# A change to a kernel

A Trainium2 kernel in raw Bass. Each change is traced through the code before it is run; then its result is given, and at the end why.

## The inputs

From the reference program:

~~~python
kernel_name = 'mk_adj_resnorm_d1_adj_r2_e5d22d'
_drawn_inputs = setup_inputs
def setup_inputs(seed: int=0):
    np.random.seed(seed)
    _w = jnp.asarray
    def _rec_inputs():
        import jax
        import jax.numpy as jnp
        _gk = jax.random.key(seed)
        x = 0.0002141 + 1 * jax.random.normal(jax.random.fold_in(_gk, 1), (128, 64, 384), jnp.float32)
        _a = jax.random.bernoulli(jax.random.fold_in(_gk, 2), 0.125, (128, 64, 64))
        _a = jnp.logical_or(_a, jnp.swapaxes(_a, -1, -2))
        _a = jnp.logical_or(_a, jnp.eye(64, dtype=bool))
        adj = _a.astype(jnp.int32)
        return (x, adj)
    x, adj = _rec_inputs()
    def _L0_gnn_setup():
        import jax, jax.numpy as jnp
        import numpy as np
        B, S, HID, DEP, DS, NTYPES = (8, 128, 384, 64, 384, 45)
        NEG = -1000000000.0
        key = jax.random.key(seed)
        ks = jax.random.split(key, 10)
        sc = lambda fan_in: 1.0 / np.sqrt(fan_in)
        return {'h': jax.random.normal(ks[0], (B, S, HID), dtype=jnp.float32), 'dep_type_matrix': jax.random.randint(ks[1], (B, S, S), 0, NTYPES), 'dep_emb_table': jax.random.normal(ks[2], (NTYPES, DEP), dtype=jnp.float32), 'W1_w': jax.random.normal(ks[3], (HID + DEP, DS), dtype=jnp.float32) * sc(HID + DEP), 'W1_b': jnp.zeros((DS,), dtype=jnp.float32), 'W2_w': jax.random.normal(ks[4], (HID + DEP, DS), dtype=jnp.float32) * sc(HID + DEP), 'W2_b': jnp.zeros((DS,), dtype=jnp.float32), 'gcn_w': jax.random.normal(ks[5], (HID, HID), dtype=jnp.float32) * sc(HID), 'gcn_b': jnp.zeros((HID,), dtype=jnp.float32), 'Wo_w': jax.random.normal(ks[6], (DS, HID), dtype=jnp.float32) * sc(DS), 'Wo_b': jnp.zeros((HID,), dtype=jnp.float32)}
    _L0_gnn_all = _L0_gnn_setup()
    _L0_gnn_in = {k: v for k, v in _L0_gnn_all.items() if k in ('dep_emb_table', 'W1_w', 'W1_b', 'W2_w', 'W2_b', 'gcn_w', 'gcn_b', 'Wo_w', 'Wo_b')}
    del _L0_gnn_all
    return {'x': x, 'adj': adj, 'L0_gnn_dep_emb_table': _L0_gnn_in['dep_emb_table'], 'L0_gnn_W1_w': _L0_gnn_in['W1_w'], 'L0_gnn_W1_b': _L0_gnn_in['W1_b'], 'L0_gnn_W2_w': _L0_gnn_in['W2_w'], 'L0_gnn_W2_b': _L0_gnn_in['W2_b'], 'L0_gnn_gcn_w': _L0_gnn_in['gcn_w'], 'L0_gnn_gcn_b': _L0_gnn_in['gcn_b'], 'L0_gnn_Wo_w': _L0_gnn_in['Wo_w'], 'L0_gnn_Wo_b': _L0_gnn_in['Wo_b']}
def setup_inputs(seed=0):
    import zlib
    import numpy as np
    out = dict(_drawn_inputs(seed))
    spreads = {'L0_gnn_W1_b': (0.0, 0.1),
     'L0_gnn_W2_b': (0.0, 0.1),
     'L0_gnn_gcn_b': (0.0, 0.1),
     'L0_gnn_Wo_b': (0.0, 0.1)}
    factors = {}
    for name, (base, spread) in spreads.items():
        noise = np.random.default_rng([zlib.crc32(name.encode()), seed]).standard_normal(out[name].shape)
        drawn = base * np.exp(spread * noise) if base else spread * noise
        out[name] = jnp.asarray(drawn.astype(out[name].dtype))
    for name, factor in factors.items():
        out[name] = (out[name] * factor).astype(out[name].dtype)
    return out
~~~

## The kernel

This version passes the check below. Parts that the changes do not touch are left out, as marked.

~~~python
from contextlib import ExitStack
import concourse.bass as bass
from concourse import mybir
F32 = mybir.dt.float32
F32R = mybir.dt.float32r
I32 = mybir.dt.int32
ALU = mybir.AluOpType
ACT = mybir.ActivationFunctionType
AX_X = mybir.AxisListType.X
AX_XY = mybir.AxisListType.XY
# ... lines 11 to 16 stand in the diff
    EDIM, NTYPES = edge.shape[0], edge.shape[1] - 2 * HID
    C = HID // P
    PAIRS = 4
    GT = PAIRS * P
    GROUPS = TOKENS // GT
    HALVES = PAIRS // 2
    HW = HID + 2
    assert 2 * NODES == P and GROUPS % 2 == 0 and GROUPS >= 4
    x_rows = x.rearrange("b n d -> (b n) d").rearrange("(g q p) d -> g p q d", q=PAIRS, p=P)
    out_rows = out.rearrange("b n d -> (b n) d").rearrange("(g q p) d -> g p q d", q=PAIRS, p=P)
    xt_cols = x_t.rearrange("(c p) (g t) -> g p c t", p=P, t=GT)
# ... lines 28 to 33 left out
    with ExitStack() as ctx:
        def sb(name, shape, dt=F32):
            return ctx.enter_context(nc.sbuf_tensor(name, shape, dt))
        def sem(name):
            return ctx.enter_context(nc.semaphore(name))
        ident = sb("ident", [P, P])
        w1t_sb = sb("w1t_sb", [P, C, HID])
        w2t_sb = sb("w2t_sb", [P, C, HID + 1])
        edge_sb = sb("edge_sb", [EDIM, NTYPES + 2 * HID])
        emb_sb = edge_sb[:, 0:NTYPES]
        w1e_sb = edge_sb[:, NTYPES:NTYPES + HID]
        w2e_sb = edge_sb[:, NTYPES + HID:NTYPES + 2 * HID]
        bias_sb = sb("bias_sb", [P, 3 * C])
        b1_sb, b2_sb, gb_sb = (bias_sb[:, n * C:(n + 1) * C] for n in range(3))
        wob_sb = sb("wob_sb", [P, HID])
        gcn_sb = sb("gcn_sb", [P, C, HID])
        wo_sb = sb("wo_sb", [P, C, HID])
        c1_sb = sb("c1_sb", [P, C])
        r_sb = sb("r_sb", [P, C])
        k_sb = sb("k_sb", [P, 1])
        m_hi = sb("m_hi", [P, C, HID], F32R)
        m_lo = sb("m_lo", [P, C, HID], F32R)
        gcn_hi = sb("gcn_hi", [P, C, HW], F32R)
        gcn_lo = sb("gcn_lo", [P, C, HW], F32R)
        wo_hi = sb("wo_hi", [P, C, HID], F32R)
        wo_lo = sb("wo_lo", [P, C, HID], F32R)
        xt_sb = sb("xt_sb", [P, 2, C, GT])
        xt_hi = sb("xt_hi", [P, 2, C, GT], F32R)
        xt_lo = sb("xt_lo", [P, 2, C, GT], F32R)
        x_sb = sb("x_sb", [P, 2, PAIRS, HID])
        adj_sb = sb("adj_sb", [P, 2, PAIRS, NODES], I32)
        neg_sb = sb("neg_sb", [P, 2, PAIRS, NODES])
        gt_sb = sb("gt_sb", [P, C, GT])
        hg_sb = sb("hg_sb", [P, 2, PAIRS, HID + 1])
# ... lines 68 to 73 left out
        attn = sb("attn", [P, PAIRS, P])
        at_sb = sb("at_sb", [P, GT])
        hs_sb = sb("hs_sb", [P, C, GT])
        hs_hi = sb("hs_hi", [P, C, GT], F32R)
        hs_lo = sb("hs_lo", [P, C, GT], F32R)
        y_sb = sb("y_sb", [P, 2, PAIRS, HID])
# ... lines 80 to 85 left out
        adj_max = sb("adj_max", [P, PAIRS, NODES], I32)
        row_max = sb("row_max", [P, 1])
# ... lines 88 to 103 left out
        bank = [ctx.enter_context(nc.psum_tensor(f"bank{i}", [P, 512], F32)) for i in range(8)]
        PROJ_BANK = bank[0:3]
        VALUE_BANK = [bank[0], bank[1], bank[3], bank[2]]
        OUT_BANK = bank[3:7]
        MIX_BANK = bank[4:7]
        score = bank[7]
        M_BANK = bank[4:7]
        edge_loaded = sem("edge_loaded")
        bias_loaded = sem("bias_loaded")
        w12_loaded = [sem(f"w12_loaded{c}") for c in range(C)]
# ... lines 114 to 119 stand in the diff
        stored = [sem(f"stored{i}") for i in range(2)]
        max_zero = sem("max_zero")
        adjmax = sem("adjmax")
        rowmax_ready = sem("rowmax_ready")
        rowmax_mm = sem("rowmax_mm")
        allmax_ready = sem("allmax_ready")
        general_ready = sem("general_ready")
# ... lines 127 to 134 stand in the diff
        rk_mm = sem("rk_mm")
        rk_ready = sem("rk_ready")
        gcn_hi_ready = sem("gcn_hi_ready")
        gcn_lo_ready = sem("gcn_lo_ready")
        wo_hi_ready = sem("wo_hi_ready")
        wo_lo_ready = sem("wo_lo_ready")
        xhi = sem("xhi")
        xlo = sem("xlo")
        negm = sem("negm")
        xb = sem("xb")
        proj_mm = sem("proj_mm")
        gt_ready = sem("gt_ready")
        score_mm = sem("score_mm")
        value_mm = sem("value_mm")
        hg_ready = sem("hg_ready")
# ... lines 150 to 156 left out
        hsr = sem("hsr")
        hshi = sem("hshi")
        hslo = sem("hslo")
        hslo1 = sem("hslo1")
        out_mm = sem("out_mm")
        added = sem("added")
        statd = sem("statd")
        aggrd = sem("aggrd")
        veps_ready = sem("veps_ready")
        rstd_ready = sem("rstd_ready")
        y_ready = sem("y_ready")
# ... lines 168 to 199 left out
        def f32(ap):
            return ap.bitcast(F32)
        def run(eng, body):
            body(0, 0, True, False)
            with eng.Fori(0, (GROUPS - 2) // 2) as i:
                body(2 * i + 1, 1, False, False)
                body(2 * i + 2, 0, False, False)
# ... lines 207 to 212 stand in the diff
            for slot in range(2):
                sp.sem_inc(stored[slot], 1)
            sp.dma_start(edge_sb[:], edge).then_inc(edge_loaded, 16)
# ... lines 216 to 223 stand in the diff
            sp.dma_start(wo_sb[:], wo_w.rearrange("(c p) n -> p c n", p=P)).then_inc(wo_loaded, 16)
            sp.dma_start(adj_sb[:, 1], adj_rows[1]).then_inc(adj_loaded[1], 16)
            sp.dma_start(x_sb[:, 0], x_rows[0]).then_inc(x_loaded[0], 16)
            def store(g, slot, h):
                qs = slice(2 * h, 2 * h + 2)
                sp.wait_ge(y_ready, HALVES * g + h + 1)
                sp.dma_start(out_rows[g][:, qs], y_sb[:, slot, qs]).then_inc(stored[slot], 16)
            sp.dma_start(x_sb[:, 1], x_rows[1]).then_inc(x_loaded[1], 16)
            with sp.Fori(0, (GROUPS - 2) // 2) as i:
                for par in (1, 0):
                    g = 2 * i + 2 - par
                    sp.wait_ge(score_mm, g)
                    sp.wait_ge(xlo, g)
                    sp.dma_start(xt_sb[:, 1 - par], xt_cols[g + 1]).then_inc(xt_loaded[1 - par], 16)
                    sp.wait_ge(masked, 3 * g)
                    sp.wait_ge(adjmax, g)
                    sp.dma_start(adj_sb[:, 1 - par], adj_rows[g + 1]).then_inc(adj_loaded[1 - par], 16)
                    sp.wait_ge(added, PAIRS * g)
# ... lines 242 to 253 stand in the diff
                    sp.wait_ge(pair_stored, 1 + 16 * n)
                    sp.dma_start(xt_sb[:, 0, :, 0:P], xt_pair[n]).then_inc(pair_xt_loaded, 16)
                    sp.dma_start(x_sb[:, 0, 0, :], x_pair[n]).then_inc(pair_x_loaded, 16)
                    sp.dma_start(adj_sb[:, 0, 0, :], adj_pair[n]).then_inc(pair_adj_loaded, 16)
                    sp.dma_start(adj_sb[:, 1, 0, :], adjt_pair[n]).then_inc(pair_adj_loaded, 16)
                    sp.wait_ge(pair_y_ready, n + 1)
                    sp.dma_start(out_pair[n], y_sb[:, 0, 0, :]).then_inc(pair_stored, 16)
                sp.wait_ge(pair_stored, 1 + 16 * (TOKENS // P))
        @block.tensor
        def _(pe):
            def three(acc, a_hi, a_lo, b_hi, b_lo, first, last):
# ... lines 265 to 274 stand in the diff
                                   xt_hi[:, par, c, :], xt_lo[:, par, c, :], c == 0, c == C - 1)
                    mm.then_inc(proj_mm, 1)
            def score_stage(g, par):
                pe.wait_ge(gt_ready, C * (g + 1))
                if not (isinstance(g, int) and g == 0):
                    pe.wait_ge(at_ready, g)
                for q in range(PAIRS):
                    for c in range(C):
                        for h in range(2):
                            ts = slice(q * P + h * NODES, q * P + (h + 1) * NODES)
                            mm = pe.matmul(score[h * NODES:(h + 1) * NODES, ts], gt_sb[:, c, ts],
# ... lines 286 to 297 stand in the diff
                               gcn_hi[:, c, :], gcn_lo[:, c, :], c == 0, c == C - 1)
                mm.then_inc(value_mm, 1)
            def turn(g):
                pe.wait_ge(normed, 2 * (g + 1))
                for q in range(PAIRS):
                    mm = pe.transpose(score[:, q * P:(q + 1) * P], attn[:, q, :], ident[:])
                mm.then_inc(turn_mm, 1)
            def mix(g, par):
                pe.wait_ge(at_ready, g + 1)
                pe.wait_ge(hg_ready, PAIRS * (g + 1))
                for f in range(C):
                    if not (isinstance(g, int) and g == 0):
                        pe.wait_ge(added, PAIRS * (g - 1) + f + 2)
                    for q in range(PAIRS):
                        ts = slice(q * P, (q + 1) * P)
# ... lines 313 to 339 stand in the diff
                    mm = pe.matmul(M_BANK[d][:, 0:HID + 1], w1t_sb[:, c, d * P:(d + 1) * P], w2t_sb[:, c, :],
                                   start=(c == 0), stop=(c == C - 1))
                    if c == C - 1:
                        mm.then_inc(m_mm, 1)
            for d in range(C):
                for c in range(C):
                    pe.matmul(score[:, d:d + 1], w2t_sb[:, c, d * P:(d + 1) * P], c1_sb[:, c:c + 1],
                              start=(c == 0), stop=(c == C - 1))
            for c in range(C):
                mm = pe.matmul(score[:, C:C + 1], c1_sb[:, c:c + 1].to_broadcast([P, P]),
                               w2t_sb[:, c, HID:HID + 1], start=(c == 0), stop=(c == C - 1))
            mm.then_inc(rk_mm, 1)
            pe.wait_ge(gcn_lo_ready, 1 + C)
# ... lines 353 to 386 stand in the diff
                                       start=True, stop=True)
                mm.then_inc(c_all_mm, 1)
                pe.wait_ge(c_all_ready, 1)
                pe.wait_ge(c12_ready, 1)
                for n, (w, c_all) in enumerate(((w1t_sb, c2_all), (w2t_sb, c1_all))):
                    for f in range(C):
                        for c in range(C):
                            pe.matmul(bank[2 + n][:, f * NTYPES:(f + 1) * NTYPES], w[:, c, f * P:(f + 1) * P],
                                      c_all[:, c, :], start=(c == 0), stop=(c == C - 1))
                for c in range(C):
                    mm = pe.matmul(bank[4][:, 0:NTYPES], ones[:].to_broadcast([P, P]), c12_all[:, c, :],
                                   start=(c == 0), stop=(c == C - 1))
                mm.then_inc(tables_mm, 1)
                pe.wait_ge(tables_ready, 1)
                with pe.Fori(0, TOKENS // P) as n:
                    pe.wait_ge(pair_xt_loaded, 16 * (n + 1))
                    for f in range(C):
                        for c in range(C):
                            for part in (m_hi, m_lo):
                                pe.matmul(bank[0][:, f * P:(f + 1) * P], f32(part[:, c, f * P:(f + 1) * P]),
                                          xt_sb[:, 0, c, 0:P], start=(c == 0 and part is m_hi),
                                          stop=(c == C - 1 and part is m_lo))
                    for acc, table in ((bank[1][:, 0:HID], gcn_sb), (bank[2][:, 0:NTYPES], u_all),
                                       (bank[3][:, 0:NTYPES], r_all)):
                        for c in range(C):
                            mm = pe.matmul(acc, xt_sb[:, 0, c, 0:P], table[:, c, :], start=(c == 0), stop=(c == C - 1))
                    mm.then_inc(pair_x_mm, 1)
                    pe.wait_ge(pair_x_ready, n + 1)
                    for c in range(C):
                        pe.matmul(score[:, 0:P], gt_sb[:, c, 0:P], xt_sb[:, 0, c, 0:P], start=(c == 0), stop=False)
                    pe.wait_ge(pair_pick, 6 * n + 3)
                    pe.matmul(score[:, 0:P], pick_r[:], ident[:], start=False, stop=True).then_inc(pair_score_mm, 1)
                    pe.wait_ge(pair_attn, n + 1)
                    pe.transpose(score[:, P:2 * P], attn[:, 0, :], ident[:]).then_inc(pair_turn_mm, 1)
                    pe.wait_ge(pair_at_ready, n + 1)
                    for f in range(C):
                        mm = pe.matmul(bank[4][:, f * P:(f + 1) * P], hg_sb[:, 0, 0, f * P:(f + 1) * P],
                                       at_sb[:, 0:P], start=True, stop=True)
                    mm.then_inc(pair_mix_mm, 1)
                    pe.wait_ge(pair_hs_ready, n + 1)
                    for c in range(C):
                        mm = pe.matmul(bank[5][:, 0:HID], hs_sb[:, c, 0:P], wo_sb[:, c, :],
                                       start=(c == 0), stop=(c == C - 1))
                    mm.then_inc(pair_out_mm, 1)
        @block.scalar
        def _(act):
            act.dma_start(bias_sb[:], biases).then_inc(bias_loaded, 16)
# ... lines 434 to 442 stand in the diff
            for d in range(C):
                act.wait_ge(gcn_lo_ready, d + 2)
                act.copy(m_hi[:, d, :], M_BANK[d][:, 0:HID]).then_inc(m_hi_ready, 1)
            split_x(1, 1)
            act.wait_ge(wo_loaded, 16)
# ... lines 448 to 458 stand in the diff
                for q in range(PAIRS):
                    a = act.activation(prob[:, q, :], rel[:, q, :], ACT.Exp, bias=nmax[:, q:q + 1],
                                       accum_out=psum_row[:, q:q + 1])
                a.then_inc(expd, 1)
                act.wait_ge(turn_mm, g + 1)
                act.copy(at_sb[:], score[:, 0:GT]).then_inc(at_ready, 1)
                for f in range(C):
# ... lines 466 to 471 stand in the diff
                    act.wait_ge(pair_rel, 5 * (n + 1))
                    act.activation(prob[:, 0, :], rel[:, 0, :], ACT.Exp, bias=nmax[:, 0:1],
                                   accum_out=psum_row[:, 0:1]).then_inc(pair_exp, 1)
                    act.wait_ge(pair_turn_mm, n + 1)
                    act.copy(at_sb[:, 0:P], score[:, P:2 * P]).then_inc(pair_at_ready, 1)
                    act.wait_ge(pair_mix_mm, n + 1)
                    for f in range(C):
                        a = act.activation(hs_sb[:, f, 0:P], bank[4][:, f * P:(f + 1) * P], ACT.Relu,
                                           bias=gb_sb[:, f:f + 1])
                    a.then_inc(pair_hs_ready, 1)
        @block.vector
        def _(dve):
            def value_out(g, slot, q):
                dve.wait_ge(value_mm, PAIRS * g + q + 1)
                dve.tensor_copy(hg_sb[:, slot, q, :], VALUE_BANK[q][:, 0:HID + 1]).then_inc(hg_ready, 1)
            def residual(g, slot, q):
                if q == 0:
                    dve.wait_ge(xb, g + 1)
                    dve.wait_ge(stored[slot], 1 + 16 * HALVES * half(g, slot))
                dve.wait_ge(out_mm, PAIRS * g + q + 1)
                dve.tensor_tensor(y_sb[:, slot, q, :], OUT_BANK[q][:, 0:HID], x_sb[:, slot, q, :],
# ... lines 493 to 514 stand in the diff
            for d in range(C):
# ... lines 516 to 521 stand in the diff
                                  ALU.subtract).then_inc(m_lo_ready, 1)
            dve.wait_ge(rk_mm, 1)
            dve.tensor_copy(k_sb[:], score[:, C:C + 1])
            dve.tensor_copy(r_sb[:], score[:, 0:C]).then_inc(rk_ready, 1)
            for q in range(2):
# ... lines 527 to 535 stand in the diff
                dve.wait_ge(negm, g + 1)
                dve.wait_ge(srow_ready, g + 1)
                if not first:
                    dve.wait_ge(expd, g)
                for q in range(PAIRS):
                    for h in range(2):
                        ps = slice(h * NODES, (h + 1) * NODES)
                        a = dve.scalar_tensor_tensor(
                            rel[ps, q, :], score[ps, q * P + h * NODES:q * P + (h + 1) * NODES],
                            srow[ps, q:q + 1], adj_sb[ps, par, q, :], ALU.add, ALU.mult)
                a.then_inc(masked, 1)
                dve.wait_ge(masked, 3 * g + 1)
                dve.tensor_tensor(rel[:], rel[:], neg_sb[:, par], ALU.add).then_inc(masked, 1)
                dve.wait_ge(masked, 3 * g + 2)
# ... lines 550 to 555 stand in the diff
                if first:
                    dve.wait_ge(attn_zero, 1)
                for h in range(2):
                    ps = slice(h * NODES, (h + 1) * NODES)
                    a = dve.tensor_tensor(attn[ps, :, h * NODES:(h + 1) * NODES], prob[ps],
                                          rsum[ps, :].rearrange("p (q o) -> p q o", o=1)
                                          .to_broadcast([NODES, PAIRS, NODES]), ALU.mult)
                a.then_inc(normed, 1)
                if not first:
# ... lines 565 to 609 stand in the diff
                dve.wait_ge(c_all_mm, 1)
                for n, (c_all, b_sb) in enumerate(((c1_all, b1_sb), (c2_all, b2_sb))):
                    for c in range(C):
                        a = dve.tensor_scalar(c_all[:, c, :], bank[n][:, c * NTYPES:(c + 1) * NTYPES],
                                              b_sb[:, c:c + 1], None, ALU.add)
# ... lines 615 to 618 left out
                for c in range(C):
                    dve.tensor_copy(u_all[:, c, :], bank[2][:, c * NTYPES:(c + 1) * NTYPES])
                    dve.tensor_copy(r_all[:, c, :], bank[3][:, c * NTYPES:(c + 1) * NTYPES])
                dve.tensor_copy(k_all[:], bank[4][:, 0:NTYPES]).then_inc(tables_ready, 1)
# ... lines 623 to 627 left out
                with dve.Fori(0, TOKENS // P) as n:
                    dve.wait_ge(pair_x_mm, n + 1)
                    for c in range(C):
                        dve.tensor_copy(gt_sb[:, c, 0:P], bank[0][:, c * P:(c + 1) * P])
                    dve.tensor_copy(hg_sb[:, 0, 0, 0:HID], bank[1][:, 0:HID])
                    dve.tensor_copy(xr_sb[:], bank[3][:, 0:NTYPES])
                    dve.tensor_tensor(xu_sb[:], bank[2][:, 0:NTYPES], k_all[:], ALU.add).then_inc(pair_x_ready, 1)
                    dve.wait_ge(pair_adj_loaded, 32 * (n + 1))
                    for side, row in ((1, xr_sb), (0, xu_sb)):
                        done = 6 * n + (0 if side else 3)
                        if not side:
                            dve.wait_ge(pair_pick, done)
                        dve.tensor_tensor(onehot[:], adj_sb[:, side, 0, :].rearrange("p (m o) -> p m o", o=1)
# ... lines 641 to 643 left out
                        dve.wait_ge(pair_pick, done + 1)
                        dve.tensor_tensor(onehot[:], onehot[:], spread(row[:]), ALU.mult).then_inc(pair_pick, 1)
                        dve.wait_ge(pair_pick, done + 2)
                        if side:
                            for h in range(2):
                                ps = slice(h * NODES, (h + 1) * NODES)
                                a = dve.tensor_reduce(pick_r[ps, ps], onehot[ps], AX_X, ALU.add)
                        else:
                            a = dve.tensor_reduce(pick_u[:], onehot[:], AX_X, ALU.add)
# ... lines 653 to 655 left out
                    for h in range(2):
                        ps = slice(h * NODES, (h + 1) * NODES)
                        a = dve.tensor_tensor(rel[ps, 0, :], score[ps, ps], pick_u[ps], ALU.add)
                    a.then_inc(pair_rel, 1)
                    dve.tensor_scalar(edges[:], adj_sb[:, 0, 0, :], 0, None, ALU.not_equal).then_inc(pair_rel, 1)
                    dve.wait_ge(pair_rel, 5 * n + 2)
                    dve.tensor_scalar(neg_sb[:, 0, 0, :], edges[:], NEG, -NEG, ALU.mult, ALU.add)
                    dve.tensor_tensor(rel[:, 0, :], rel[:, 0, :], edges[:], ALU.mult).then_inc(pair_rel, 1)
                    dve.wait_ge(pair_rel, 5 * n + 3)
                    dve.tensor_tensor(rel[:, 0, :], rel[:, 0, :], neg_sb[:, 0, 0, :], ALU.add).then_inc(pair_rel, 1)
# ... lines 666 to 670 left out
                    for h in range(2):
                        ps = slice(h * NODES, (h + 1) * NODES)
                        a = dve.tensor_tensor(attn[ps, 0, ps], prob[ps, 0, :],
# ... lines 674 to 677 left out
                    dve.tensor_tensor(y_sb[:, 0, 0, :], bank[5][:, 0:HID], x_sb[:, 0, 0, :],
                                      ALU.add).then_inc(pair_y, 1)
                    dve.wait_ge(pair_y, 3 * n + 1)
                    dve.tensor_tensor(y_sb[:, 0, 0, :], y_sb[:, 0, 0, :], wob_sb[:], ALU.add).then_inc(pair_y, 1)
                    dve.wait_ge(pair_y, 3 * n + 2)
                    dve.bn_stats(stats[:, 0, :], y_sb[:, 0, 0, :]).then_inc(pair_y, 1)
# ... lines 684 to 687 left out
                    dve.tensor_scalar(y_sb[:, 0, 0, :], y_sb[:, 0, 0, :], mv[:, 0, 0:1], rstd[:, 0:1],
                                      ALU.subtract, ALU.mult).then_inc(pair_y_ready, 1)
        @block.gpsimd
        def _(pool):
            def split_x(g, slot):
                pool.wait_ge(xhi, g + 1)
                pool.wait_ge(adj_loaded[slot], 16 * (half(g, slot) + 1))
                if not isinstance(g, int) or g > 1:
                    pool.wait_ge(masked, 3 * (g - 1))
                pool.tensor_tensor(xt_lo[:, slot], xt_sb[:, slot], f32(xt_hi[:, slot]),
                                   ALU.subtract).then_inc(xlo, 1)
            def mask(g, slot):
                pool.tensor_scalar(neg_sb[:, slot], adj_sb[:, slot], NEG, -NEG, ALU.mult, ALU.add).then_inc(negm, 1)
            def bias_x(g, slot):
                pool.wait_ge(x_loaded[slot], 16 * (half(g, slot) + 1))
# ... lines 703 to 711 stand in the diff
                pool.tensor_tensor(rstd[:, qs], veps[:, qs], mhalf[:, qs], ALU.pow).then_inc(rstd_ready, 1)
            pool.memset(mhalf[:], -0.5)
            pool.memset(eps_sb[:], EPS)
            pool.iota(kinds[:], pattern=[[1, NTYPES]], base=0, channel_multiplier=0).then_inc(kinds_ready, 1)
            pool.memset(ident[:], 0.0).then_inc(ident_zero, 1)
# ... lines 717 to 723 stand in the diff
            pool.wait_ge(wob_loaded, 16)
            bias_x(0, 0)
            def body(g, par, first, last):
                if not first and not last:
# ... lines 728 to 744 stand in the diff
                    pool.tensor_tensor(veps[:, 0:1], mv[:, 0, 1:2], eps_sb[:, 0:1], ALU.add).then_inc(pair_veps, 1)
                    pool.wait_ge(pair_veps, n + 1)
                    pool.tensor_tensor(rstd[:, 0:1], veps[:, 0:1], mhalf[:, 0:1], ALU.pow).then_inc(pair_rstd, 1)
# ... lines 748 to 780 left out
~~~

## The check

Each version is built for the chip and then run in the instruction-level simulator with its race detector on. The run must end, and the outputs must be finite and agree with the reference within bounds. A version can fail by a data race, a semaphore race, a deadlock, NaN or inf, wrong values, a read of memory that it has not written, or a refusal by the build. The simulator fills memory that was never written with NaN and refuses most reads of bytes that still belong to an earlier tile.

## Change 1, to the kernel above

~~~diff
--- before.py
+++ after.py
@@ -11,6 +11,7 @@
 P = 128
 NEG = 1.0e9
 EPS = 1e-5
+WARM_UP = 2
 def gnn_layernorm_kernel(nc, x, x_t, adj, adj_t, edge, biases, w1_t, w2_t, gcn_w, wo_w, wo_b, out):
     HID, TOKENS = x_t.shape
     NODES = adj.shape[2]
@@ -114,6 +115,7 @@
         gcn_loaded = sem("gcn_loaded")
         wob_loaded = sem("wob_loaded")
         wo_loaded = sem("wo_loaded")
+        xt0_loaded = sem("xt0_loaded")
         xt_loaded = [sem(f"xt_loaded{i}") for i in range(2)]
         x_loaded = [sem(f"x_loaded{i}") for i in range(2)]
         adj_loaded = [sem(f"adj_loaded{i}") for i in range(2)]
@@ -127,8 +129,12 @@
         ident_zero = sem("ident_zero")
         ident_ready = sem("ident_ready")
         attn_zero = sem("attn_zero")
-        c_mm = sem("c_mm")
-        c_ready = sem("c_ready")
+        c2_mm = sem("c2_mm")
+        c1_mm = sem("c1_mm")
+        c2_ready = sem("c2_ready")
+        c1_ready = sem("c1_ready")
+        xt0_hi = sem("xt0_hi")
+        xt0_lo = sem("xt0_lo")
         m_mm = sem("m_mm")
         m_hi_ready = sem("m_hi_ready")
         m_lo_ready = sem("m_lo_ready")
@@ -207,6 +213,7 @@
             body(GROUPS - 1, 1, False, True)
         def half(g, slot):
             return g // 2 if isinstance(g, int) else (g - slot) // 2
+        STORES = [HALVES * (GROUPS // 2), HALVES * (GROUPS // 2 - 1) + PAIRS]
         block = ctx.enter_context(nc.Block())
         @block.sync
         def _(sp):
@@ -216,8 +223,9 @@
             for c in range(C):
                 sp.dma_start(w2t_sb[:, c, 0:HID], w2_t[c * P:(c + 1) * P]).then_inc(w12_loaded[c], 16)
                 sp.dma_start(w1t_sb[:, c], w1_t[c * P:(c + 1) * P]).then_inc(w12_loaded[c], 16)
+            sp.dma_start(xt_sb[:, 0, :, 0:GT // 2], xt_cols[0][:, :, 0:GT // 2]).then_inc(xt0_loaded, 16)
             sp.dma_start(gcn_sb[:], gcn_w.rearrange("(c p) n -> p c n", p=P)).then_inc(gcn_loaded, 16)
-            sp.dma_start(xt_sb[:, 0], xt_cols[0]).then_inc(xt_loaded[0], 16)
+            sp.dma_start(xt_sb[:, 0, :, GT // 2:GT], xt_cols[0][:, :, GT // 2:GT]).then_inc(xt_loaded[0], 16)
             sp.dma_start(adj_sb[:, 0], adj_rows[0]).then_inc(adj_loaded[0], 16)
             sp.dma_start(xt_sb[:, 1], xt_cols[1]).then_inc(xt_loaded[1], 16)
             sp.dma_start(wob_sb[:], wo_b.to_broadcast([P, HID])).then_inc(wob_loaded, 16)
@@ -242,12 +250,14 @@
                     sp.dma_start(x_sb[:, 1 - par], x_rows[g + 1]).then_inc(x_loaded[1 - par], 16)
                     for h in range(HALVES):
                         store(g - 1, 1 - par, h)
-            for g in (GROUPS - 2, GROUPS - 1):
-                for h in range(HALVES):
-                    store(g, g % 2, h)
+            for h in range(HALVES):
+                store(GROUPS - 2, 0, h)
+            for q in range(PAIRS):
+                sp.wait_ge(y_ready, HALVES * (GROUPS - 1) + q + 1)
+                sp.dma_start(out_rows[GROUPS - 1][:, q], y_sb[:, 1, q]).then_inc(stored[1], 16)
             again = is_general(sp)
             for slot in range(2):
-                sp.wait_ge(stored[slot], 1 + 16 * HALVES * (GROUPS // 2))
+                sp.wait_ge(stored[slot], 1 + 16 * STORES[slot])
             with sp.If(again):
                 sp.sem_inc(pair_stored, 1)
                 with sp.Fori(0, TOKENS // P) as n:
@@ -265,10 +275,10 @@
                 pe.matmul(acc, a_hi, b_hi, start=first, stop=False)
                 pe.matmul(acc, a_hi, b_lo, start=False, stop=False)
                 return pe.matmul(acc, a_lo, b_hi, start=False, stop=last)
-            def proj(g, par):
+            def proj(g, par, all_values=False):
                 pe.wait_ge(xlo, g + 1)
                 for f in range(C):
-                    pe.wait_ge(hg_ready, PAIRS * g + min(f + 1, 2))
+                    pe.wait_ge(hg_ready, PAIRS * (g + 1) if all_values and f == 2 else PAIRS * g + min(f + 1, 2))
                     fs = slice(f * P, (f + 1) * P)
                     for c in range(C):
                         mm = three(PROJ_BANK[f][:, 0:GT], m_hi[:, c, fs], m_lo[:, c, fs],
@@ -286,12 +296,15 @@
                                            xt_sb[:, par, c, ts], start=(c == 0), stop=(c == C - 1))
                 mm.then_inc(score_mm, 1)
             def value(g, par, q):
-                pe.wait_ge(xlo, g + 1)
+                if isinstance(g, int) and g == 0 and q < 2:
+                    pe.wait_ge(xt0_lo, 1)
+                else:
+                    pe.wait_ge(xlo, g + 1)
                 if q < 2:
                     if not isinstance(g, int) or g > 0:
                         pe.wait_ge(gt_ready, C * (g - 1) + q + 1)
                 elif q == 3:
-                    pe.wait_ge(gt_ready, C * (g + 1))
+                    pe.wait_ge(gt_ready, C if isinstance(g, int) and g == 1 else C * (g + 1))
                 ts = slice(q * P, (q + 1) * P)
                 for c in range(C):
                     mm = three(VALUE_BANK[q][:, 0:HW], xt_hi[:, par, c, ts], xt_lo[:, par, c, ts],
@@ -313,27 +326,35 @@
                         mm = pe.matmul(MIX_BANK[f][:, ts], hg_sb[:, par, q, f * P:(f + 1) * P], at_sb[:, ts],
                                        start=True, stop=True)
                     mm.then_inc(mix_mm, 1)
-            def out_stage(g, q):
-                if q > 0:
-                    pe.wait_ge(hsr, C * g + q)
-                elif not (isinstance(g, int) and g == GROUPS - 1):
-                    pe.wait_ge(hg_ready, PAIRS * (g + 1) + 3)
+            def out_chunk(g, q, c):
+                if c == 0:
+                    if q > 0:
+                        pe.wait_ge(hsr, C * g + q)
+                    elif not (isinstance(g, int) and g == GROUPS - 1):
+                        pe.wait_ge(hg_ready, PAIRS * (g + 1) + 3)
                 ts = slice(q * P, (q + 1) * P)
-                for c in range(C):
-                    if c == 1:
-                        pe.wait_ge(hslo1, g + 1)
-                    else:
-                        pe.wait_ge(hslo, 2 * g + (1 if c == 0 else 2))
-                    mm = three(OUT_BANK[q][:, 0:HID], hs_hi[:, c, ts], hs_lo[:, c, ts],
-                               wo_hi[:, c, :], wo_lo[:, c, :], c == 0, c == C - 1)
-                mm.then_inc(out_mm, 1)
+                acc = OUT_BANK[q][:, 0:HID]
+                pe.wait_ge(hshi, C * g + c + 1)
+                pe.matmul(acc, hs_hi[:, c, ts], wo_hi[:, c, :], start=(c == 0), stop=False)
+                pe.matmul(acc, hs_hi[:, c, ts], wo_lo[:, c, :], start=False, stop=False)
+                if c == 1:
+                    pe.wait_ge(hslo1, g + 1)
+                else:
+                    pe.wait_ge(hslo, 2 * g + (1 if c == 0 else 2))
+                mm = pe.matmul(acc, hs_lo[:, c, ts], wo_hi[:, c, :], start=False, stop=(c == C - 1))
+                if c == C - 1:
+                    mm.then_inc(out_mm, 1)
+            pe.wait_ge(attn_zero, 1)
+            for _ in range(WARM_UP):
+                pe.matmul(OUT_BANK[0][:, 0:HID], attn[:, 0, :], attn[:, 0:C, :].rearrange("p q n -> p (q n)"),
+                          start=True, stop=True)
             pe.wait_ge(edge_loaded, 16)
-            for n, w in enumerate((w1e_sb, w2e_sb)):
+            for n, w, done in ((1, w2e_sb, c2_mm), (0, w1e_sb, c1_mm)):
                 for c in range(C):
                     mm = pe.matmul(score[:, n * C + c:n * C + c + 1], w[:, c * P:(c + 1) * P], emb_sb[:, 1:2],
                                    start=True, stop=True)
-            mm.then_inc(c_mm, 1)
-            pe.wait_ge(c_ready, 2)
+                mm.then_inc(done, 1)
+            pe.wait_ge(c2_ready, 1)
             for c in range(C):
                 pe.wait_ge(w12_loaded[c], 32)
                 for d in range(C):
@@ -353,34 +374,46 @@
             for q in range(2):
                 value(0, 0, q)
             pe.wait_ge(m_lo_ready, C)
+            proj(0, 0)
+            value(0, 0, 2)
+            value(0, 0, 3)
             def body(g, par, first, last):
-                proj(g, par)
-                value(g, par, 2)
-                value(g, par, 3)
                 score_stage(g, par)
                 if first:
+                    for q in range(3):
+                        value(1, 1, q)
                     pe.wait_ge(ident_ready, 1)
                     pe.wait_ge(wo_lo_ready, 1)
                 else:
                     for q in range(PAIRS):
-                        out_stage(g - 1, q)
-                if not last:
-                    value(g + 1, 1 - par, 0)
+                        for c in range(C):
+                            out_chunk(g - 1, q, c)
+                    if not last:
+                        value(g + 1, 1 - par, 0)
+                turn(g)
                 if first:
-                    value(g + 1, 1 - par, 1)
-                turn(g)
-                if not first and not last:
+                    value(1, 1, 3)
+                elif not last:
                     value(g + 1, 1 - par, 1)
                 mix(g, par)
+                if not last:
+                    proj(g + 1, 1 - par, all_values=first)
+                if not first and not last:
+                    value(g + 1, 1 - par, 2)
+                    value(g + 1, 1 - par, 3)
             run(pe, body)
+            for c in range(C):
+                for q in range(2):
+                    out_chunk(GROUPS - 1, q, c)
+            for q in range(2, PAIRS):
+                for c in range(C):
+                    out_chunk(GROUPS - 1, q, c)
             pe.wait_ge(rowmax_ready, 1)
             pe.wait_ge(at_ready, GROUPS)
             pe.transpose(score[0:1, 0:P], row_max[:], ident[:]).then_inc(rowmax_mm, 1)
-            for q in range(PAIRS):
-                out_stage(GROUPS - 1, q)
             with pe.If(is_general(pe)):
                 for slot in range(2):
-                    pe.wait_ge(stored[slot], 1 + 16 * HALVES * (GROUPS // 2))
+                    pe.wait_ge(stored[slot], 1 + 16 * STORES[slot])
                 for n, w in enumerate((w1e_sb, w2e_sb)):
                     for c in range(C):
                         mm = pe.matmul(bank[n][:, c * NTYPES:(c + 1) * NTYPES], w[:, c * P:(c + 1) * P], emb_sb,
@@ -434,9 +467,17 @@
             def split_x(g, slot):
                 act.wait_ge(xt_loaded[slot], 16 * (half(g, slot) + 1))
                 act.copy(xt_hi[:, slot], xt_sb[:, slot]).then_inc(xhi, 1)
+            def project_out(g):
+                for f in range(C):
+                    act.wait_ge(proj_mm, C * g + f + 1)
+                    act.activation(gt_sb[:, f, :], PROJ_BANK[f][:, 0:GT], ACT.Identity,
+                                   bias=r_sb[:, f:f + 1]).then_inc(gt_ready, 1)
+            act.wait_ge(xt0_loaded, 16)
+            act.copy(xt_hi[:, 0, :, 0:GT // 2], xt_sb[:, 0, :, 0:GT // 2]).then_inc(xt0_hi, 1)
             act.wait_ge(gcn_loaded, 16)
             act.copy(gcn_hi[:, :, 0:HID], gcn_sb[:]).then_inc(gcn_hi_ready, 1)
-            split_x(0, 0)
+            act.wait_ge(xt_loaded[0], 16)
+            act.copy(xt_hi[:, 0, :, GT // 2:GT], xt_sb[:, 0, :, GT // 2:GT]).then_inc(xhi, 1)
             for d in range(C):
                 act.wait_ge(m_mm, d + 1)
                 act.copy(gcn_hi[:, d, HID:HW], M_BANK[d][:, HID:HID + 1].to_broadcast([P, 2])).then_inc(gcn_hi_ready, 1)
@@ -448,11 +489,8 @@
             act.copy(wo_hi[:], wo_sb[:]).then_inc(wo_hi_ready, 1)
             act.wait_ge(rk_ready, 1)
             act.wait_ge(bias_loaded, 16)
+            project_out(0)
             def body(g, par, first, last):
-                for f in range(C):
-                    act.wait_ge(proj_mm, C * g + f + 1)
-                    act.activation(gt_sb[:, f, :], PROJ_BANK[f][:, 0:GT], ACT.Identity,
-                                   bias=r_sb[:, f:f + 1]).then_inc(gt_ready, 1)
                 if not first and not last:
                     split_x(g + 1, 1 - par)
                 act.wait_ge(masked, 3 * (g + 1))
@@ -466,6 +504,8 @@
                     act.wait_ge(mix_mm, C * g + f + 1)
                     act.activation(hs_sb[:, f, :], MIX_BANK[f][:, 0:GT], ACT.Relu,
                                    bias=gb_sb[:, f:f + 1]).then_inc(hsr, 1)
+                if not last:
+                    project_out(g + 1)
             run(act, body)
             with act.If(is_general(act)):
                 with act.Fori(0, TOKENS // P) as n:
@@ -493,22 +533,27 @@
                                   ALU.add).then_inc(added, 1)
                 dve.wait_ge(added, PAIRS * g + q + 1)
                 dve.bn_stats(stats[:, q, :], y_sb[:, slot, q, :]).then_inc(statd, 1)
-            def moments(h):
-                for q in (2 * h, 2 * h + 1):
+            def moments(pairs):
+                for q in pairs:
                     a = dve.bn_aggr(mv[:, q, :], stats[:, q, :])
                 a.then_inc(aggrd, 1)
-            def normalise(g, slot, h):
-                dve.wait_ge(rstd_ready, HALVES * g + h + 1)
-                for q in (2 * h, 2 * h + 1):
+            def normalise(g, slot, n, pairs):
+                dve.wait_ge(rstd_ready, HALVES * g + n)
+                for q in pairs:
                     a = dve.tensor_scalar(y_sb[:, slot, q, :], y_sb[:, slot, q, :], mv[:, q, 0:1], rstd[:, q:q + 1],
                                           ALU.subtract, ALU.mult)
                 a.then_inc(y_ready, 1)
             dve.memset(attn[:], 0.0).then_inc(attn_zero, 1)
             dve.memset(adj_max[:], 0).then_inc(max_zero, 1)
-            dve.wait_ge(c_mm, 1)
             dve.wait_ge(bias_loaded, 16)
-            dve.tensor_tensor(w2t_sb[:, :, HID], score[:, C:2 * C], b2_sb, ALU.add).then_inc(c_ready, 1)
-            dve.tensor_tensor(c1_sb[:], score[:, 0:C], b1_sb, ALU.add).then_inc(c_ready, 1)
+            dve.wait_ge(c2_mm, 1)
+            dve.tensor_tensor(w2t_sb[:, :, HID], score[:, C:2 * C], b2_sb, ALU.add).then_inc(c2_ready, 1)
+            dve.wait_ge(c1_mm, 1)
+            dve.tensor_tensor(c1_sb[:], score[:, 0:C], b1_sb, ALU.add).then_inc(c1_ready, 1)
+            halves = [slice(0, GT // 2), slice(GT // 2, GT)]
+            dve.wait_ge(xt0_hi, 1)
+            dve.tensor_tensor(xt_lo[:, 0, :, halves[0]], xt_sb[:, 0, :, halves[0]], f32(xt_hi[:, 0, :, halves[0]]),
+                              ALU.subtract).then_inc(xt0_lo, 1)
             dve.wait_ge(gcn_hi_ready, 1)
             dve.tensor_tensor(gcn_lo[:, :, 0:HID], gcn_sb[:], f32(gcn_hi[:, :, 0:HID]),
                               ALU.subtract).then_inc(gcn_lo_ready, 1)
@@ -516,6 +561,9 @@
                 dve.wait_ge(gcn_hi_ready, d + 2)
                 dve.tensor_tensor(gcn_lo[:, d, HID:HW], M_BANK[d][:, HID:HID + 1].to_broadcast([P, 2]),
                                   f32(gcn_hi[:, d, HID:HW]), ALU.subtract).then_inc(gcn_lo_ready, 1)
+            dve.wait_ge(xhi, 1)
+            dve.tensor_tensor(xt_lo[:, 0, :, halves[1]], xt_sb[:, 0, :, halves[1]], f32(xt_hi[:, 0, :, halves[1]]),
+                              ALU.subtract).then_inc(xlo, 1)
             for d in range(C):
                 dve.wait_ge(m_hi_ready, d + 1)
                 dve.tensor_tensor(m_lo[:, d, :], M_BANK[d][:, 0:HID], f32(m_hi[:, d, :]),
@@ -527,9 +575,9 @@
                 value_out(0, 0, q)
             dve.wait_ge(wo_hi_ready, 1)
             dve.tensor_tensor(wo_lo[:], wo_sb[:], f32(wo_hi[:]), ALU.subtract).then_inc(wo_lo_ready, 1)
+            for q in range(2, PAIRS):
+                value_out(0, 0, q)
             def body(g, par, first, last):
-                value_out(g, par, 2)
-                value_out(g, par, 3)
                 dve.wait_ge(hg_ready, PAIRS * (g + 1))
                 dve.tensor_scalar(srow[:], hg_sb[:, par, :, HID], k_sb[:, 0:1], None, ALU.add).then_inc(srow_ready, 1)
                 dve.wait_ge(score_mm, g + 1)
@@ -550,6 +598,11 @@
                 dve.tensor_reduce(nmax[:], rel[:], AX_X, ALU.max, negate=True).then_inc(masked, 1)
                 if not first:
                     residual(g - 1, 1 - par, 0)
+                if first:
+                    dve.wait_ge(max_zero, 1)
+                else:
+                    dve.wait_ge(adjmax, g)
+                dve.tensor_tensor(adj_max[:], adj_max[:], adj_sb[:, par], ALU.max).then_inc(adjmax, 1)
                 dve.wait_ge(expd, g + 1)
                 dve.reciprocal(rsum[:], psum_row[:]).then_inc(normed, 1)
                 dve.wait_ge(normed, 2 * g + 1)
@@ -565,45 +618,48 @@
                     residual(g - 1, 1 - par, 1)
                     dve.wait_ge(statd, PAIRS * (g - 1) + 2)
                     residual(g - 1, 1 - par, 2)
-                    moments(0)
+                    moments((0, 1))
                     residual(g - 1, 1 - par, 3)
                     dve.wait_ge(statd, PAIRS * g)
-                if not last:
+                if first:
+                    for q in range(PAIRS):
+                        value_out(1, 1, q)
+                elif not last:
                     value_out(g + 1, 1 - par, 0)
-                if not first:
-                    moments(1)
-                    normalise(g - 1, 1 - par, 0)
-                if not last:
+                    moments((2, 3))
+                    normalise(g - 1, 1 - par, 1, (0, 1))
                     value_out(g + 1, 1 - par, 1)
-                if not first:
-                    normalise(g - 1, 1 - par, 1)
-                if first:
-                    dve.wait_ge(max_zero, 1)
+                    normalise(g - 1, 1 - par, 2, (2, 3))
                 else:
-                    dve.wait_ge(adjmax, g)
-                dve.tensor_tensor(adj_max[:], adj_max[:], adj_sb[:, par], ALU.max).then_inc(adjmax, 1)
-                if last:
-                    dve.wait_ge(adjmax, GROUPS)
-                    dve.tensor_reduce(row_max[:], adj_max[:], AX_XY, ALU.max).then_inc(rowmax_ready, 1)
+                    moments((2, 3))
                 for f in range(C):
                     dve.wait_ge(hsr, C * g + f + 1)
                     dve.tensor_copy(hs_hi[:, f, :], hs_sb[:, f, :]).then_inc(hshi, 1)
-                    if f == 1:
-                        dve.wait_ge(hshi, C * g + 2)
+                    if (f != 1) if last else (f == 1):
+                        dve.wait_ge(hshi, C * g + f + 1)
                         dve.tensor_tensor(hs_lo[:, f, :], hs_sb[:, f, :], f32(hs_hi[:, f, :]),
-                                          ALU.subtract).then_inc(hslo1, 1)
+                                          ALU.subtract).then_inc(hslo if last else hslo1, 1)
+                if not first and not last:
+                    value_out(g + 1, 1 - par, 2)
+                    value_out(g + 1, 1 - par, 3)
+                if last:
+                    normalise(g - 1, 1 - par, 1, (0, 1))
+                    normalise(g - 1, 1 - par, 2, (2, 3))
+                    dve.wait_ge(adjmax, GROUPS)
+                    dve.tensor_reduce(row_max[:], adj_max[:], AX_XY, ALU.max).then_inc(rowmax_ready, 1)
             run(dve, body)
+            g = GROUPS - 1
+            for q in range(PAIRS):
+                residual(g, 1, q)
+                dve.wait_ge(statd, PAIRS * g + q + 1)
+                moments((q,))
+                if q > 0:
+                    normalise(g, 1, q, (q - 1,))
+            normalise(g, 1, PAIRS, (PAIRS - 1,))
             dve.wait_ge(rowmax_mm, 1)
             dve.tensor_reduce(all_max[:], score[0:1, 0:P], AX_X, ALU.max).then_inc(allmax_ready, 1)
             dve.wait_ge(allmax_ready, 1)
             dve.tensor_scalar(general[:], all_max[:], 1.0, None, ALU.is_gt).then_inc(general_ready, 1)
-            g = GROUPS - 1
-            for h in range(HALVES):
-                residual(g, 1, 2 * h)
-                residual(g, 1, 2 * h + 1)
-                dve.wait_ge(statd, PAIRS * g + 2 * h + 2)
-                moments(h)
-                normalise(g, 1, h)
             with dve.If(is_general(dve)):
                 dve.memset(ones[:], 1.0)
                 dve.memset(pick_r[:], 0.0).then_inc(zero_ready, 1)
@@ -703,9 +759,8 @@
                 pool.tensor_tensor(x_sb[:, slot], x_sb[:, slot],
                                    wob_sb[:].rearrange("p (o n) -> p o n", o=1).to_broadcast([P, PAIRS, HID]),
                                    ALU.add).then_inc(xb, 1)
-            def inverse_std(g, h):
-                qs = slice(2 * h, 2 * h + 2)
-                n = HALVES * g + h + 1
+            def inverse_std(g, part, qs):
+                n = HALVES * g + part + 1
                 pool.wait_ge(aggrd, n)
                 pool.tensor_tensor(veps[:, qs], mv[:, qs, 1], eps_sb[:, qs], ALU.add).then_inc(veps_ready, 1)
                 pool.wait_ge(veps_ready, n)
@@ -717,7 +772,7 @@
             pool.wait_ge(ident_zero, 1)
             pool.affine_select(out=ident[:], in_=ident[:], compare_op=ALU.not_equal, fill=1.0, base=0,
                                pattern=[[-1, P]], channel_multiplier=1).then_inc(ident_ready, 1)
-            split_x(0, 0)
+            pool.wait_ge(adj_loaded[0], 16)
             mask(0, 0)
             split_x(1, 1)
             mask(1, 1)
@@ -728,17 +783,17 @@
                     split_x(g + 1, 1 - par)
                     mask(g + 1, 1 - par)
                 if not first:
-                    inverse_std(g - 1, 0)
-                    inverse_std(g - 1, 1)
+                    inverse_std(g - 1, 0, slice(0, 2))
+                    inverse_std(g - 1, 1, slice(2, 4))
                 if not last:
                     bias_x(g + 1, 1 - par)
-                for f in (0, 2):
+                for f in ((1,) if last else (0, 2)):
                     pool.wait_ge(hshi, C * g + f + 1)
                     pool.tensor_tensor(hs_lo[:, f, :], hs_sb[:, f, :], f32(hs_hi[:, f, :]),
-                                       ALU.subtract).then_inc(hslo, 1)
+                                       ALU.subtract).then_inc(hslo1 if last else hslo, 1)
             run(pool, body)
-            for h in range(HALVES):
-                inverse_std(GROUPS - 1, h)
+            for q in range(PAIRS):
+                inverse_std(GROUPS - 1, q, slice(q, q + 1))
             with pool.If(is_general(pool)):
                 with pool.Fori(0, TOKENS // P) as n:
                     pool.wait_ge(pair_aggr, n + 1)
~~~

### Trace

1. The hunks in order:
   - `WARM_UP = 2` is added. New semaphores are `xt0_loaded`, `c2_mm`, `c1_mm`, `c2_ready`, `c1_ready`, `xt0_hi`, `xt0_lo`; `c_mm` and `c_ready` go.
   - `STORES` sets the store totals per slot.
   - sync: the first `xt_sb[:, 0]` load is split in two; the last group is stored by pair.
   - tensor: `proj` gains `all_values`; `value` uses `xt0_lo` for g = 0, q < 2; `out_stage` becomes `out_chunk`; warm-up matmuls go into bank 3; the `score` columns for c2 are made before those for c1; `c_ready` 2 becomes `c2_ready` 1; proj and values move ahead of the body.
   - scalar: `project_out` moves; `xt_hi` slot 0 is copied in halves.
   - vector: the c2 and c1 adds are split; the slot 0 `xt_lo` subtracts move here; `adj_max`, moments, normalise and value copies move.
   - gpsimd: `split_x(0, 0)` goes; `inverse_std` takes a slice; the last group's `hs_lo` duties swap with vector.

2. Stores. `STORES[0]` = 2 · GROUPS/2; `STORES[1]` = 2 · (GROUPS/2 − 1) + 4. With the seed increment of 1, slot 1 ends at 1 + 16 · STORES[1]: two DMAs for each of its groups but the last, then four. `x` has 128 · 64 = 8192 tokens and GT = 512, so GROUPS is 16: 16 and 18. In the tail, `y_ready` starts at 30 and rises by one for each pair, and sync waits for 31 to 34. The counts agree.

3. Warm-up. Does PE read `attn` before it is written? `dve.memset(attn[:], 0.0).then_inc(attn_zero, 1)` and `pe.wait_ge(attn_zero, 1)` close that. The output is 384 fp32 columns of bank 3, within the 512 that the Trainium skill's PSUM page allows one matmul. The next user of bank 3 is `value(0, 0, 2)`, also on PE and with `start`, so the zeros do not survive.

4. The c2/c1 split. The loop is `for n, w, done in ((1, w2e_sb, c2_mm), (0, w1e_sb, c1_mm))`. With C = 3, PE writes `score` columns 3 to 5, increments `c2_mm`, and goes straight on to columns 0 to 2 of the same bank 7. DVE waits for `bias_loaded` and `c2_mm` and reads `score[:, C:2 * C]`.
   Can that read run beside the writes to columns 0 to 2? No wait stands on PE between the two loops, and DVE waits for `c1_mm` only after its first add. The Trainium skill's PSUM page says that a TensorE write and a VectorE read of one bank and quadrant collide even at disjoint columns. Nothing orders this pair.

5. The second half of the split. DVE does `dve.wait_ge(c1_mm, 1)` and then writes `c1_sb[:]` with `.then_inc(c1_ready, 1)`. Who waits for `c1_ready`? The name is new, so unchanged lines cannot wait on it, and no added line does. Formerly `pe.wait_ge(c_ready, 2)` covered both adds; now PE has only `pe.wait_ge(c2_ready, 1)`.
   PE goes on: for c = 0, 1, 2 it waits for `w12_loaded[c]` 32 and runs nine M matmuls into banks 4 to 6. It then issues `pe.matmul(score[:, d:d + 1], w2t_sb[:, c, d * P:(d + 1) * P], c1_sb[:, c:c + 1], ...)`. Lines 340 to 352 are printed whole and hold no other wait before `pe.wait_ge(gcn_lo_ready, 1 + C)`, which stands after those matmuls.
   Could the order come indirectly? `c2_ready` 1 is raised by the DVE instruction before the c1 add, and `w12_loaded` is raised by DMAs. Neither implies that the c1 add has completed. So PE's read of `c1_sb` is unordered with DVE's write of it, and PE's write of `score` columns 0 to 2 is unordered with DVE's read of those columns. In practice the c1 add probably finishes early, since the weight loads are long, but no semaphore says so.

6. `xlo`. The first increment now comes from DVE (the second half of slot 0), the second from Pool's `split_x(1, 1)`, which waits for `xhi` 2 and `adj_loaded[1]`. Does `xhi` 2 imply DVE's subtract? ACT reaches `split_x(1, 1)` after `gcn_lo_ready` 4, which DVE raises before its `xt_lo` subtract, so it does not. PE's `xlo` 1 wait in `proj(0, 0)` stands behind `pe.wait_ge(m_lo_ready, C)`, which DVE raises after that subtract, so DVE's increment meets it. So this is no second fault.

7. The early values of group 1. `value(1, 1, 2)` writes bank 3, last written by `value(0, 0, 2)` and read by DVE's `value_out(0, 0, 2)`, which raises `hg_ready` to 3. PE's waits before it are `xlo` 2, `gt_ready` up to 3 and `hg_ready` up to 2. None orders that DVE read; `hg_ready` 3 or more is awaited only later, in `mix`. This too is an unordered access to bank 3.

8. Does anything stop the run earlier? `value(1, 1, 3)` waits for `gt_ready` 3, already raised by `project_out(0)`. `proj(1, 1, all_values=True)` waits at f = 2 for `hg_ready` 8, fed by DVE's four `value_out(1, 1, q)`, whose `value_mm` increments all precede proj on PE. No cycle there, and the setup phase has none either. The added operands are ordinary SBUF slices and PSUM outputs of PE; Pool touches no PSUM in the added lines.

9. Weighing. The earliest fault is in the setup: the bank 7 overlap of step 4 and the missing wait for `c1_ready` of step 5, the latter unordered on every schedule. The bank 3 fault comes later. The race detector should report an unordered DVE/PE pair on `score` or `c1_sb`, so the forecast is a data race.

Verdict before the run: it fails with a data race (chance of passing: 3 in 100).

### Result

The version failed with a data race.

~~~text
PsumBankConflict: PSUM bank conflict (core 0): DVE READ(bank7) and the earlier PE WRITE(bank7) both use PSUM bank 7, partitions 0-31, and nothing orders them: the earlier instruction is PE instruction #8 and engine DVE is only synchronized with PE instructions through #5.
Prior Instruction I-242 :  PE Matmult out=[dt.float32@bank7_set+2:[[512, 128], [1, 1]]] in=[dt.float32@edge_sb_set+1:[[813, 64], [1, 1]], dt.float32@edge_sb_set+301:[[813, 64], [1, 128]]] start_tensor_calc=True stop_tensor_calc=True tile_size=(64, 128) tile_position=(0, 0)  update:S[c1_mm]++1
Current Instruction I-1395 : DVE TensorTensor wait:S[c2_mm]>=1 out=[dt.float32@w2t_sb_set+384:[[1155, 128], [385, 3]]] in=[dt.float32@bank7_set+3:[[512, 128], [1, 3]], dt.float32@bias_sb_set+3:[[9, 128], [1, 3]]] op=AluOpType.add  update:S[c2_ready]++1
~~~

## Trying a fix

Step 4 found it: PE #8 is the last c1 matmul, while DVE's `c2_mm` wait covers only #5. Moving the c1 sums to bank 2 keeps the early c2 add. Steps 5 and 7 found the missing waits on `c1_ready` and `hg_ready`, also mended; Pool gets a wait on `xlo` besides.

~~~diff
--- before.py
+++ after.py
@@ -350,7 +350,7 @@
                           start=True, stop=True)
             pe.wait_ge(edge_loaded, 16)
-            for n, w, done in ((1, w2e_sb, c2_mm), (0, w1e_sb, c1_mm)):
+            for acc, w, done in ((score[:, C:2 * C], w2e_sb, c2_mm), (bank[2][:, 0:C], w1e_sb, c1_mm)):
                 for c in range(C):
-                    mm = pe.matmul(score[:, n * C + c:n * C + c + 1], w[:, c * P:(c + 1) * P], emb_sb[:, 1:2],
+                    mm = pe.matmul(acc[:, c:c + 1], w[:, c * P:(c + 1) * P], emb_sb[:, 1:2],
                                    start=True, stop=True)
                 mm.then_inc(done, 1)
@@ -363,4 +363,5 @@
                     if c == C - 1:
                         mm.then_inc(m_mm, 1)
+            pe.wait_ge(c1_ready, 1)
             for d in range(C):
                 for c in range(C):
@@ -382,4 +383,6 @@
                 if first:
                     for q in range(3):
+                        if q == 2:
+                            pe.wait_ge(hg_ready, 3)
                         value(1, 1, q)
                     pe.wait_ge(ident_ready, 1)
@@ -550,5 +553,5 @@
             dve.tensor_tensor(w2t_sb[:, :, HID], score[:, C:2 * C], b2_sb, ALU.add).then_inc(c2_ready, 1)
             dve.wait_ge(c1_mm, 1)
-            dve.tensor_tensor(c1_sb[:], score[:, 0:C], b1_sb, ALU.add).then_inc(c1_ready, 1)
+            dve.tensor_tensor(c1_sb[:], bank[2][:, 0:C], b1_sb, ALU.add).then_inc(c1_ready, 1)
             halves = [slice(0, GT // 2), slice(GT // 2, GT)]
             dve.wait_ge(xt0_hi, 1)
@@ -775,4 +778,5 @@
             pool.wait_ge(adj_loaded[0], 16)
             mask(0, 0)
+            pool.wait_ge(xlo, 1)
             split_x(1, 1)
             mask(1, 1)
~~~

The c2 read and the c1 writes now use different banks, and `c1_ready` orders the `c1_sb` read and every later use of bank 2. Pool's `xlo` increment follows DVE's, and `hg_ready` 3 covers the bank 3 read. None of the three added waits closes a cycle: their increments need nothing that PE or Pool issues after them. The reordered steady state and the tail were recounted without a gap; a hazard resting on a left-out line is the remaining risk. Chance of passing: 84 in 100.

The patched version passed the check.

The pass bears out the bank split. The three added waits were not tested apart, and the patched version was not run on a chip. The patch cures the reported conflict and keeps the early c2 add. It gives up Pool's freedom to run `split_x(1, 1)` before DVE's second slot 0 subtract. A separate semaphore for that subtract, awaited by `proj(0, 0)`, would be another way to keep the two `xlo` increments apart, but PE's remaining `xlo` counts would then have to be one lower.

## Why change 1 failed

The rule that decides the case is bank and quadrant, whatever the columns; it is in the message and in the Trainium skill's PSUM page. Before the change one `c_mm` followed all six matmuls, so both DVE reads came after every write. By that page an overlap on a chip raises `PSUM_COLLISION`, and a colliding read mostly gets wrong data, so the result of a run on a chip would be in danger whenever the two overlap in time.

The trace in hindsight. Step 4 decided it. Between the two candidates of step 9, `score` or `c1_sb`, the result settles on `score`.

The faults of steps 5 and 7 were never run by themselves. The patched version has a wait for each, so its pass does not show which of them the check would have reported.

In step 6 the bytes read by `proj(0, 0)` were safe already: `pe.wait_ge(m_lo_ready, C)` precedes it, and DVE raises that after its `xlo` subtract.

To carry over. When one completion semaphore is split so that a reader may start earlier, list what the producer still writes in the same PSUM bank and quadrant after the earlier signal, and check that each part of the old order is still kept before the consumer's first read of the data, by a wait on the new semaphore or by another chain of waits.
